# First-pair preparation of the second layer's folded weights: key bias carried as an extra matmul column, new bank placement, reordered GpSimd work

A Trainium2 kernel in raw Bass, reviewed for correctness before it was run.

## The reference

~~~python
import numpy as np
import jax
import jax.numpy as jnp
def _softmax(x, axis=-1):
    return jax.nn.softmax(x, axis=axis)
def _gelu(x):
    return jax.nn.gelu(x, approximate=True)
def _silu(x):
    return jax.nn.silu(x)
def _sigmoid(x):
    return jax.nn.sigmoid(x)
def _layernorm(x, axis=-1, eps=1e-05):
    m = jnp.mean(x, axis=axis, keepdims=True)
    v = jnp.var(x, axis=axis, keepdims=True)
    return (x - m) / jnp.sqrt(v + eps)
def _scatter_add(tgt, idx, src, axis=0):
    return tgt.at[idx].add(src)
def _segment_sum(src, seg, n):
    return jax.ops.segment_sum(src, seg, n)
kernel_name = 'mk_xattn_seq_d2_seqx_r2_f2312b'
def setup_inputs(seed: int=0):
    np.random.seed(seed)
    _w = jnp.asarray
    def _rec_inputs():
        import jax
        import jax.numpy as jnp
        _rk = jax.random.key(seed)
        x = -0.000125 + 0.9999 * jax.random.normal(jax.random.fold_in(_rk, 1), (32, 256, 512), jnp.float32)
        _lenS = 256 - jax.random.randint(jax.random.fold_in(_rk, 7), (32,), 0, max(1, 256 // 4) + 1, jnp.int32)
        _lenS2 = 256 - jax.random.randint(jax.random.fold_in(_rk, 8), (32,), 0, max(1, 256 // 4) + 1, jnp.int32)
        _ctx_512P = jax.random.normal(jax.random.fold_in(_rk, 11), (32, 16, 256), jnp.float32)
        _ctx_512c = jax.random.dirichlet(jax.random.fold_in(_rk, 511), 0.3 * jnp.ones((16,), jnp.float32), (32, 256))
        _ctx_512t = jnp.einsum('bsk,bkd->bsd', _ctx_512c, _ctx_512P)
        _ctx_512t = _ctx_512t * jax.lax.rsqrt(jnp.mean(jnp.square(_ctx_512t)) + 1e-12) * 0.953939
        ctx_512 = 0.000227908 + 0.99994 * (_ctx_512t + 0.3 * jax.random.normal(jax.random.fold_in(_rk, 611), (32, 256, 256), jnp.float32))
        return (x, ctx_512)
    x, ctx_512 = _rec_inputs()
    def _L0_xattn_setup():
        import jax, jax.numpy as jnp
        import numpy as np
        B, T, E = (8, 2048, 512)
        M, L = (128, 256)
        EPS = 1e-06
        key = jax.random.key(seed)
        ks = jax.random.split(key, 5)
        return {'emb': jax.random.normal(ks[0], (B, T, E), dtype=jnp.float32), 'latent': jax.random.normal(ks[1], (B, M, L), dtype=jnp.float32), 'Wq': jax.random.normal(ks[2], (E, E), dtype=jnp.float32) * (1.0 / np.sqrt(E)), 'bq': jnp.zeros((E,), dtype=jnp.float32), 'Wk': jax.random.normal(ks[3], (L, E), dtype=jnp.float32) * (1.0 / np.sqrt(L)), 'bk': jnp.zeros((E,), dtype=jnp.float32), 'Wv': jax.random.normal(ks[4], (L, E), dtype=jnp.float32) * (1.0 / np.sqrt(L)), 'bv': jnp.zeros((E,), dtype=jnp.float32), 'gamma': jnp.ones((E,), dtype=jnp.float32), 'beta': jnp.zeros((E,), dtype=jnp.float32)}
    _L0_xattn_all = _L0_xattn_setup()
    _L0_xattn_in = {k: v for k, v in _L0_xattn_all.items() if k in ('Wq', 'bq', 'Wk', 'bk', 'Wv', 'bv', 'gamma', 'beta')}
    del _L0_xattn_all
    def _L1_xattn_setup():
        import jax, jax.numpy as jnp
        import numpy as np
        QUERY_DIM = 512
        KEY_DIM = 256
        HIDDEN_DIM = 512
        B, LQ, LK = (8, 1024, 1024)
        key = jax.random.key(seed)
        ks = jax.random.split(key, 10)
        s_q = 1.0 / np.sqrt(QUERY_DIM)
        s_k = 1.0 / np.sqrt(KEY_DIM)
        s_h = 1.0 / np.sqrt(HIDDEN_DIM)
        return {'query': jax.random.normal(ks[0], (B, LQ, QUERY_DIM), jnp.float32), 'key': jax.random.normal(ks[1], (B, LK, KEY_DIM), jnp.float32), 'Wq': jax.random.uniform(ks[2], (QUERY_DIM, HIDDEN_DIM), jnp.float32, -s_q, s_q), 'bq': jax.random.uniform(ks[3], (HIDDEN_DIM,), jnp.float32, -s_q, s_q), 'Wk': jax.random.uniform(ks[4], (KEY_DIM, HIDDEN_DIM), jnp.float32, -s_k, s_k), 'bk': jax.random.uniform(ks[5], (HIDDEN_DIM,), jnp.float32, -s_k, s_k), 'Wv': jax.random.uniform(ks[6], (KEY_DIM, HIDDEN_DIM), jnp.float32, -s_k, s_k), 'bv': jax.random.uniform(ks[7], (HIDDEN_DIM,), jnp.float32, -s_k, s_k), 'Wo': jax.random.uniform(ks[8], (HIDDEN_DIM, QUERY_DIM), jnp.float32, -s_h, s_h), 'bo': jax.random.uniform(ks[9], (QUERY_DIM,), jnp.float32, -s_h, s_h)}
    _L1_xattn_all = _L1_xattn_setup()
    _L1_xattn_in = {k: v for k, v in _L1_xattn_all.items() if k in ('Wq', 'bq', 'Wk', 'bk', 'Wv', 'bv', 'Wo', 'bo')}
    del _L1_xattn_all
    return {'x': x, 'ctx_512': ctx_512, 'L0_xattn_Wq': _L0_xattn_in['Wq'], 'L0_xattn_bq': _L0_xattn_in['bq'], 'L0_xattn_Wk': _L0_xattn_in['Wk'], 'L0_xattn_bk': _L0_xattn_in['bk'], 'L0_xattn_Wv': _L0_xattn_in['Wv'], 'L0_xattn_bv': _L0_xattn_in['bv'], 'L0_xattn_gamma': _L0_xattn_in['gamma'], 'L0_xattn_beta': _L0_xattn_in['beta'], 'L1_xattn_Wq': _L1_xattn_in['Wq'], 'L1_xattn_bq': _L1_xattn_in['bq'], 'L1_xattn_Wk': _L1_xattn_in['Wk'], 'L1_xattn_bk': _L1_xattn_in['bk'], 'L1_xattn_Wv': _L1_xattn_in['Wv'], 'L1_xattn_bv': _L1_xattn_in['bv'], 'L1_xattn_Wo': _L1_xattn_in['Wo'], 'L1_xattn_bo': _L1_xattn_in['bo']}
def reference(x, ctx_512, L0_xattn_Wq, L0_xattn_bq, L0_xattn_Wk, L0_xattn_bk, L0_xattn_Wv, L0_xattn_bv, L0_xattn_gamma, L0_xattn_beta, L1_xattn_Wq, L1_xattn_bq, L1_xattn_Wk, L1_xattn_bk, L1_xattn_Wv, L1_xattn_bv, L1_xattn_Wo, L1_xattn_bo):
    import jax
    import jax.numpy as jnp
    def _L0_xattn_ref(emb, latent, Wq, bq, Wk, bk, Wv, bv, gamma, beta):
        import jax, jax.numpy as jnp
        import numpy as np
        B, T, E = (8, 2048, 512)
        M, L = (128, 256)
        EPS = 1e-06
        q = jnp.einsum('bte,ef->btf', emb, Wq) + bq
        k = jnp.einsum('bml,le->bme', latent, Wk) + bk
        v = jnp.einsum('bml,le->bme', latent, Wv) + bv
        scale = 1.0 / jnp.sqrt(jnp.asarray(E, dtype=q.dtype))
        w = jnp.einsum('bte,bme->btm', q, k) * scale
        w = jax.nn.softmax(w, axis=1)
        pred = jnp.einsum('btm,bme->bte', w, v)
        x = pred + emb
        mu = jnp.mean(x, axis=-1, keepdims=True)
        var = jnp.var(x, axis=-1, keepdims=True)
        return (x - mu) * jax.lax.rsqrt(var + EPS) * gamma + beta
    def _L1_xattn_ref(query, key, Wq, bq, Wk, bk, Wv, bv, Wo, bo):
        import jax, jax.numpy as jnp
        import numpy as np
        QUERY_DIM = 512
        KEY_DIM = 256
        HIDDEN_DIM = 512
        B, LQ, LK = (8, 1024, 1024)
        scale = HIDDEN_DIM ** (-0.5)
        Q = jnp.einsum('bqd,dh->bqh', query, Wq) + bq
        K = jnp.einsum('bkd,dh->bkh', key, Wk) + bk
        V = jnp.einsum('bkd,dh->bkh', key, Wv) + bv
        scores = jnp.einsum('bqh,bkh->bqk', Q, K) * scale
        weights = jax.nn.softmax(scores, axis=-1)
        attended = jnp.einsum('bqk,bkh->bqh', weights, V)
        out = jnp.einsum('bqh,hd->bqd', attended, Wo) + bo
        return query + out
    x = _L0_xattn_ref(x, ctx_512, L0_xattn_Wq, L0_xattn_bq, L0_xattn_Wk, L0_xattn_bk, L0_xattn_Wv, L0_xattn_bv, L0_xattn_gamma, L0_xattn_beta)
    x = _L1_xattn_ref(x, ctx_512, L1_xattn_Wq, L1_xattn_bq, L1_xattn_Wk, L1_xattn_bk, L1_xattn_Wv, L1_xattn_bv, L1_xattn_Wo, L1_xattn_bo)
    return x
_drawn_inputs = setup_inputs
def setup_inputs(seed=0):
    import zlib
    import numpy as np
    out = dict(_drawn_inputs(seed))
    spreads = {'L0_xattn_bq': (0.0, 0.8),
     'L0_xattn_bk': (0.0, 0.1),
     'L0_xattn_bv': (0.0, 0.1),
     'L0_xattn_gamma': (1.0, 0.2),
     'L0_xattn_beta': (0.0, 0.1)}
    factors = {'L1_xattn_Wq': 2.779,
     'L1_xattn_bq': 8.0,
     'L1_xattn_Wk': 2.768,
     'L1_xattn_bk': 8.0,
     'L1_xattn_bv': 3.01}
    for name, (base, spread) in spreads.items():
        noise = np.random.default_rng([zlib.crc32(name.encode()), seed]).standard_normal(out[name].shape)
        drawn = base * np.exp(spread * noise) if base else spread * noise
        out[name] = jnp.asarray(drawn.astype(out[name].dtype))
    for name, factor in factors.items():
        out[name] = (out[name] * factor).astype(out[name].dtype)
    return out
~~~

## The kernel before

This version passed the check below.

Parts that the change does not touch are left out, as marked.

~~~python
from contextlib import ExitStack
import concourse.bass as bass
from concourse import mybir
F32 = mybir.dt.float32
F32R = mybir.dt.float32r
ALU = mybir.AluOpType
ACT = mybir.ActivationFunctionType
AX_X = mybir.AxisListType.X
P = 128
BANKS = 8
LOWEST = -3.4028235e38
EPS = 1e-6
FRONT = {"xT", "cT", "y", "s0", "rs", "wc", "pr"}
def tiles(name, n):
    return [(name, k) for k in range(n)]
STEADY = (tiles("xT", 4) + tiles("cT", 2) + tiles("y", 2) + tiles("nT", 4) + tiles("s0", 2)
          + tiles("y1", 2) + [("wc", 0), ("rs", 0), ("wc", 1)] + tiles("s1", 2) + tiles("pr", 2) + tiles("pt", 2)
          + [("pr", 2), ("pc", 0), ("pr", 3), ("pc", 1)] + tiles("out", 4))
PREP0 = [("wqT0", 0)] + tiles("wkT0", 2) + [("wqT0", 1), ("wqT0", 2), ("wqT0", 3)] + tiles("wqk0", 2)
PREP1A = tiles("wqT1", 4) + tiles("wkT1", 2) + tiles("wvT1", 2)
PREP1B = tiles("wqk1", 2)
PREP1C = [("wvo", 0), ("u1", 0), ("c1", 0), ("wvo", 1), ("bo1", 0)]
PREP_BANKS = (7, 3, 4, 0, 1, 2, 5, 6) + (0, 1, 2, 3, 4, 5) + (2, 3, 6, 7) + (3, 1, 0, 6, 7)
def place_banks():
    bank, turn = {}, 0
    for t in STEADY:
        if t[0] == "rs":
            bank[t] = (turn + 4) % BANKS
        else:
            bank[t] = turn % BANKS
            turn += 1
    bank["u0", 0], bank["rb", 0] = 5, 7
    bank.update(zip(PREP0 + PREP1A + PREP1B + PREP1C, PREP_BANKS))
    return bank
BANK = place_banks()
# ... lines 36 to 40 left out
FIRST = insert_after(front_only(STEADY), ("y", 1), tiles("u0", 1) + PREP1A)
FIRST = insert_after(FIRST, ("s0", 0), tiles("rb", 1))
FIRST = insert_after(FIRST, ("s0", 1), PREP1B)
FIRST = insert_after(FIRST, ("pr", 3), PREP1C)
FIRST = PREP0 + FIRST
LATE = (1, 2, 3)
BANK["late", 1], BANK["late", 2], BANK["late", 3] = 5, 0, 4
BEFORE_LAST = [t for t in STEADY if t[0] != "out" or t[1] not in LATE]
LAST = insert_after([t for t in STEADY if t[0] not in FRONT], ("nT", 3), [("late", 1)])
LAST = insert_after(LAST, ("y1", 1), [("late", 2)])
LAST = insert_after(LAST, ("pt", 0), [("late", 3)]) + [("end", 0)]
BANK["end", 0] = 0
class Iteration:
# ... lines 54 to 70 left out
    def fill(self, tile):
        b = BANK[tile]
        def upto(order, end):
            return sum(1 for t in order[:end] if BANK[t] == b)
        if self.j is None and self.known == 0:
# ... lines 76 to 81 left out
def two_cross_attentions(nc, x, ctx, wq0, bq0, wk0, bk0, wv0, bv0, gamma, beta,
                         wq1, bq1, wk1, bk1, wv1, bv1, wo1, bo1, out):
    S, T, D = x.shape
    M, C = ctx.shape[1:]
    PAIRS = S // 2
    KD, KC = D // P, C // P
    J = 2 * T // P
    RT, RM = T // P, M // P
    SCALE = float(D) ** -0.5
# ... lines 91 to 94 left out
    r0_rows = nc.dram_tensor("r0_rows", (J * P,), F32).ap()
    with ExitStack() as whole:
        def sb(name, shape, dt=F32, scope=whole):
            return scope.enter_context(nc.sbuf_tensor(name, shape, dt))
        def pair(name, shape, scope=whole):
            return sb(name + "_hi", shape, F32R, scope), sb(name + "_lo", shape, F32R, scope)
        def sem(name):
            return whole.enter_context(nc.semaphore(name))
        psum = [whole.enter_context(nc.psum_tensor(f"bank{b}", [P, 512], F32)) for b in range(BANKS)]
# ... lines 104 to 112 left out
        WQK = [pair("wqk0", [P, KD, C]), pair("wqk1", [P, KD, C])]
        WV0 = pair("wv0", [P, KC, D])
        WVO = pair("wvo", [P, KC, D])
# ... lines 116 to 119 left out
        XN = [sb("x_even", [P, J, D]), sb("x_odd", [P, J, D])]
# ... lines 121 to 123 left out
        XT = pair("xT", [P, KD, J * P])
        Y = pair("y", [P, KC, J * P])
        E0 = sb("e0", [P, 2, RM, T])
        N = sb("n", [P, J, D])
# ... lines 128 to 130 left out
        RB = sb("rb", [P, J * P])
# ... lines 132 to 138 left out
        CT_odd, CN_odd = pair("cT_odd", [P, KC, J * P]), pair("cn_odd", [P, J, C])
        W = pair("w", [P, 2, RM, T])
        WC = pair("wc", [P, 2, KC, T])
        CT, CN = [CT_even, CT_odd], [CN_even, CN_odd]
        WQT0, WKT0 = XT, [t[:].rearrange("p a (b c) -> p (a b) c", c=C) for t in Y]
        with ExitStack() as stage1:
            wq1_sb = sb("wq1_sb", [P, KD, D], scope=stage1)
            wqT1 = sb("wqT1", [P, KD, D], scope=stage1)
            wk1_sb = sb("wk1_sb", [P, KC, D], scope=stage1)
            wkT1 = sb("wkT1", [P, KD, C], scope=stage1)
            wv1_sb = sb("wv1_sb", [P, KC, D], scope=stage1)
            wvT1 = sb("wvT1", [P, KD, C], scope=stage1)
            wo1_sb = sb("wo1_sb", [P, KD, D], scope=stage1)
            bo1_b = sb("bo1_b", [P, D], scope=stage1)
            bq0_b = sb("bq0_b", [P, D], scope=stage1)
            bk0_b = sb("bk0_b", [P, D], scope=stage1)
            bk1_b = sb("bk1_b", [P, D], scope=stage1)
            betaq = sb("betaq", [P, KD], scope=stage1)
            bq1_col, bk1_col = sb("bq1_col", [P, KD], scope=stage1), sb("bk1_col", [P, KD], scope=stage1)
            dots = [sb(f"dots{n}", [P, KD + KC + 1], scope=stage1) for n in range(2)]
        NT = pair("nT", [P, KD, J * P])
        Y1 = pair("y1", [P, KC, J * P])
        PT = pair("pt", [P, 2, RM, T])
        PC = pair("pc", [P, 2, KC, T])
        E1 = sb("e1", [P, 2, RT, M])
        R = sb("r", [P, J, D])
        r1s, negmx1, neg1, sum1, rinv1 = (sb(n, [P, J]) for n in ("r1s", "negmx1", "neg1", "sum1", "rinv1"))
        stats = sb("stats", [P, J, 6])
        mv = sb("mv", [P, J, 2])
# ... lines 168 to 172 left out
        emptied = [sem(f"emptied{b}") for b in range(BANKS)]
        x_loaded = [sem("x_even_loaded"), sem("x_odd_loaded")]
        ctx_loaded = sem("ctx_loaded")
        last_stored = sem("last_stored")
        ROWS = 4
        rows_in_or_stored = sem("rows_in_or_stored")
        wq0_loaded = [sem(f"wq0_block{k}_loaded") for k in range(KD)]
        wk0_loaded = [sem(f"wk0_block{c}_loaded") for c in range(KC)]
        loaded = {n: sem(f"{n}_loaded") for n in
                  ("wv0", "rows0", "rows1", "cols", "wq1", "wk1", "wv1", "wo1")}
        ident_ready, consts_ready, zeroed = sem("ident_ready"), sem("consts_ready"), sem("zeroed")
        wv0_hi, wv0_ready, gscale_ready = sem("wv0_rounded"), sem("wv0_ready"), sem("gscale_ready")
        dots_ready, u_ready, c_ready = sem("dots_ready"), sem("u_ready"), sem("c_ready")
        betaq_products, betaq_ready = sem("betaq_products"), sem("betaq_ready")
        bq1_complete, bq1_loaded = sem("bq1_complete"), sem("bq1_loaded")
        bvwo_ready, beta_added = sem("bvwo_ready"), sem("beta_added_to_bo")
        prep_hi, first_hi = sem("prep_hi"), sem("first_weights_hi")
        hi = {n: sem(f"{n}_hi_ready") for n in ("xT", "cT", "cn", "y", "w", "wc", "nT", "y1", "pt", "pc")}
        cn_lo, w_lo_added = sem("cn_lo_ready"), sem("w_lo_added")
# ... lines 192 to 202 left out
        block = whole.enter_context(nc.Block())
        def at(tile):
            return psum[BANK[tile]]
        def wait_filled(eng, it, name, k=0):
            eng.wait_ge(filled[BANK[name, k]], it.fill((name, k)))
        def wait_emptied(eng, it, name, k=0):
            eng.wait_ge(emptied[BANK[name, k]], it.fill((name, k)))
        before_last = Iteration(PAIRS, PAIRS - 1)
        def probs0(b, mt):
# ... lines 212 to 222 left out
        def _(sp):
# ... lines 224 to 227 left out
            def rows_of(t, start):
                return t[bass.ds(start, J * P), :].rearrange("(j p) d -> p j d", p=P)
            def by_partition(v):
                return v.rearrange("(k p) -> p k", p=P)
            sp.dma_start(wq0_sb[:, 0, :], wq0[0:P, :]).then_inc(wq0_loaded[0], 16)
            for c in range(KC):
                sp.dma_start(wk0_sb[:, c, :], wk0[c * P:(c + 1) * P, :]).then_inc(wk0_loaded[c], 16)
            for k in range(1, KD):
                sp.dma_start(wq0_sb[:, k, :], wq0[k * P:(k + 1) * P, :]).then_inc(wq0_loaded[k], 16)
            for t, v in ((bq0_b, bq0), (bk0_b, bk0)):
                sp.dma_start(t[:], v.partition_broadcast(P)).then_inc(loaded["rows0"], 16)
            sp.dma_start(XN[0][:], rows_of(x_rows, 0)).then_inc(x_loaded[0], 16)
            sp.dma_start(ctxn[:], rows_of(ctx_rows, 0)).then_inc(ctx_loaded, 16)
            sp.dma_start(wv0_sb[:], wv0.rearrange("(k p) e -> p k e", p=P)).then_inc(loaded["wv0"], 16)
            for t, v in ((bv0_b, bv0), (gamma_b, gamma), (beta_b, beta), (bo1_b, bo1)):
                sp.dma_start(t[:], v.partition_broadcast(P)).then_inc(rows_in_or_stored, 16)
            sp.dma_start(wq1_sb[:], wq1.rearrange("(k p) e -> p k e", p=P)).then_inc(loaded["wq1"], 16)
            sp.dma_start(bk1_b[:], bk1.partition_broadcast(P)).then_inc(loaded["rows1"], 16)
            with nc.allow_non_contiguous_dma("two vectors, one element per partition"):
                for t, v in ((gamma_col, gamma), (bv1_col, bv1)):
                    sp.dma_start(t[:], by_partition(v)).then_inc(loaded["cols"], 16)
            sp.dma_start(wk1_sb[:], wk1.rearrange("(k p) e -> p k e", p=P)).then_inc(loaded["wk1"], 16)
            sp.dma_start(wv1_sb[:], wv1.rearrange("(k p) e -> p k e", p=P)).then_inc(loaded["wv1"], 16)
            with nc.allow_non_contiguous_dma("two vectors, one element per partition"):
                for t, v in ((bq1_col, bq1), (bk1_col, bk1)):
                    sp.dma_start(t[:], by_partition(v)).then_inc(bq1_loaded, 16)
            def write_r0(ready, spread_before):
                sp.wait_ge(r0s_ready, ready)
                if spread_before is not None:
                    sp.wait_ge(rb_loaded, spread_before)
                sp.dma_start(r0_rows.rearrange("(p j) -> p j", p=P), r0s[:]).then_inc(r0_written, 16)
            def spread_r0(written, biased):
                sp.wait_ge(r0_written, written)
                sp.wait_ge(x_biased, biased)
                sp.dma_start(RB[:], r0_rows.partition_broadcast(P)).then_inc(rb_loaded, 16)
            def iteration(it):
                if it.more:
# ... lines 265 to 275 left out
                if it.more:
# ... lines 277 to 280 left out
                    if not it.back:
                        sp.dma_start(wo1_sb[:], wo1.rearrange("(k p) e -> p k e", p=P)).then_inc(loaded["wo1"], 16)
                    sp.wait_ge(filled[BANK["cT", KC - 1]], cT_filled)
                    sp.wait_ge(cn_lo, cn_cut)
                    sp.dma_start(ctxn[:], rows_of(ctx_rows, upcoming)).then_inc(ctx_loaded, 16)
                    write_r0(r0_made, r0_spread)
                    spread_r0(r0_in_rows, rb_free)
                if it.back and not it.before_last and not it.last:
                    for j in range(J):
                        sp.wait_ge(emptied[BANK["out", j]], out_made[j])
                    sp.dma_start(rows_of(out_rows, finished), R[:]).then_inc(rows_in_or_stored, 16)
                if it.last:
                    for j in range(J):
                        wait_emptied(sp, *((it, "late", j) if j in LATE else (before_last, "out", j)))
                    sp.dma_start(rows_of(out_rows, (PAIRS - 2) * J * P), R[:]).then_inc(rows_in_or_stored, 16)
                    for j in range(J - 1):
# ... lines 297 to 308 left out
        def _(pe):
            def begin(it, name, k=0):
                n = it.fill((name, k))
                if it.j is not None or n > 1:
                    pe.wait_ge(emptied[BANK[name, k]], n - 1)
                return at((name, k))
            def end(mm, name, k=0):
                mm.then_inc(filled[BANK[name, k]], 1)
            def passes(w, m):
                return ((w[0], m[0]), (w[0], m[1]), (w[1], m[0]))
            def product(dst, terms, last=True, first=True):
                for n, (w, m) in enumerate(terms):
                    mm = pe.matmul(dst, w, m, start=first and n == 0, stop=last and n == len(terms) - 1)
                return mm
            def transposes(it, name, k, blocks):
                dst = begin(it, name, k)
                for n, src in enumerate(blocks):
                    mm = pe.transpose(dst[:, n * P:(n + 1) * P], src, ident[:])
                end(mm, name, k)
            def weight_product(it, L, wqT, wkT, k):
                g, h = divmod(k, 2)
                dst = begin(it, f"wqk{L}", g) if h == 0 else at((f"wqk{L}", g))
                for e in range(KD):
                    mm = pe.matmul(dst[:, h * C:(h + 1) * C], wqT[:, e, k * P:(k + 1) * P], wkT[:, e, :],
                                   start=e == 0, stop=e == KD - 1)
                if h == 1:
                    end(mm, f"wqk{L}", g)
            def spread(it, name, columns):
                transposes(it, name, 0, [columns[:, k:k + 1].to_broadcast([P, P]) for k in range(KD)])
            def transpose_kv(it, name, w, arrived):
                pe.wait_ge(arrived, 16)
                for g in range(2):
                    transposes(it, name, g, [w[:, c, e * P:(e + 1) * P]
                                             for e in (2 * g, 2 * g + 1) for c in range(KC)])
            def warm_up(bank, times):
                for _ in range(times):
                    pe.matmul(psum[bank][:], ones_r[:], ones_r[:, 0:1].to_broadcast([P, 512]), start=True, stop=True)
# ... lines 346 to 393 left out
            def spread_u0(it):
                pe.wait_ge(u_ready, 1)
                spread(it, "u0", terms[0])
            def prepare1a(it):
                pe.wait_ge(loaded["wq1"], 16)
                for e in range(KD):
                    transposes(it, "wqT1", e, [wq1_sb[:, k, e * P:(e + 1) * P] for k in range(KD)])
                transpose_kv(it, "wkT1", wk1_sb, loaded["wk1"])
                transpose_kv(it, "wvT1", wv1_sb, loaded["wv1"])
            def prepare1b(it):
                for e in range(KD):
                    wait_emptied(pe, it, "wqT1", e)
                for g in range(2):
                    wait_emptied(pe, it, "wkT1", g)
                for k in range(KD):
                    weight_product(it, 1, wqT1, wkT1, k)
            def column_products1(it):
                pe.wait_ge(bq1_complete, 1)
                dst = begin(it, "c1")
                weights = [wkT1[:, e, c * P:(c + 1) * P] for c in range(KC) for e in range(KD)]
                weights += [bk1_col[:, e:e + 1].to_broadcast([P, P]) for e in range(KD)]
                for n, w in enumerate(weights):
                    c, e = divmod(n, KD)
                    mm = pe.matmul(dst[:, c:c + 1], w, betaq[:, e:e + 1], start=e == 0, stop=e == KD - 1)
                    if n < len(weights) - 1:
                        yield
                end(mm, "c1")
                yield
            def prepare1c(it):
                for g in range(2):
                    wait_emptied(pe, it, "wvT1", g)
                pe.wait_ge(loaded["wo1"], 16)
                dst = begin(it, "wvo", 0)
                end(product(dst[:], [(wvT1[:, h, 0:P], wo1_sb[:, h, :]) for h in range(KD)]), "wvo", 0)
                pe.wait_ge(u_ready, 2)
                spread(it, "u1", terms[1])
                dst = begin(it, "wvo", 1)
                small = None
                for h in range(KD):
                    mm = pe.matmul(dst[:], wvT1[:, h, P:2 * P], wo1_sb[:, h, :], start=h == 0, stop=h == KD - 1)
                    if h == KD - 1:
                        end(mm, "wvo", 1)
                    small = small or column_products1(it)
                    for _ in range(KC + 1):
# ... lines 438 to 449 left out
            def transpose_n(it):
                pe.wait_ge(n_ready, it.times(J, 0))
                for k in range(KD):
                    transposes(it, "nT", k, [N[:, j, k * P:(k + 1) * P] for j in range(J)])
            def project(it, name, source, wqk, src):
                for c in range(KC):
                    dst = begin(it, name, c)
# ... lines 457 to 463 left out
            def spread_first_r0(it):
                pe.wait_ge(r0s_ready, 1)
                spread(it, "rb", r0s)
            def scores0(it, blocks=range(2)):
                ct = CT[it.parity]
                if blocks[0] == 0:
# ... lines 470 to 633 left out
        def _(act):
            def round_bank(it, name, k, dst, bias=None):
# ... lines 636 to 638 left out
                else:
                    i = act.activation(dst, at((name, k))[:], ACT.Copy)
                i.then_inc(hi[name] if name in hi else prep_hi, 1)
            def copy_bank(it, name, k, dst):
                wait_filled(act, it, name, k)
                act.activation(dst, at((name, k))[:], ACT.Copy).then_inc(emptied[BANK[name, k]], 1)
            def two(t, g):
                return t[:, 2 * g:2 * g + 2, :].rearrange("p k c -> p (k c)")
            def round_weights(it, L, k, scale):
                g, h = divmod(k, 2)
                wait_filled(act, it, f"wqk{L}", g)
                act.activation(WQK[L][0][:, k, :], at((f"wqk{L}", g))[:, h * C:(h + 1) * C], ACT.Copy,
                               scale=scale).then_inc(prep_hi, 1)
            def prepare0(it):
                def round_wq0(k):
                    wait_filled(act, it, "wqT0", k)
                    act.activation(WQT0[0][:, :, k * P:(k + 1) * P],
                                   at(("wqT0", k))[:].rearrange("p (e d) -> p e d", e=KD), ACT.Copy)\
                       .then_inc(first_hi, 1)
                round_wq0(0)
                for g in range(2):
                    wait_filled(act, it, "wkT0", g)
                    act.activation(two(WKT0[0], g), at(("wkT0", g))[:], ACT.Copy).then_inc(first_hi, 1)
                for k in range(1, KD):
                    round_wq0(k)
                for k in range(KD):
                    round_weights(it, 0, k, SCALE)
            def prepare1a(it):
                for e in range(KD):
                    copy_bank(it, "wqT1", e, wqT1[:, e, :])
                for g in range(2):
                    copy_bank(it, "wkT1", g, two(wkT1, g))
                for g in range(2):
                    copy_bank(it, "wvT1", g, two(wvT1, g))
            def prepare1b(it, blocks):
                act.wait_ge(gscale_ready, 1)
                for k in blocks:
                    round_weights(it, 1, k, gscale[:, k:k + 1])
            def cut_v0(it):
                act.wait_ge(loaded["wv0"], 16)
                act.activation(WV0[0][:], wv0_sb[:], ACT.Copy).then_inc(wv0_hi, 1)
            def beta_terms(it, blocks):
                for e in blocks:
                    act.wait_ge(betaq_products, e + 1)
                    act.activation(N[:, e, :], N[:, e, :], ACT.Copy,
                                   accum_out=betaq[:, e:e + 1]).then_inc(betaq_ready, 1)
            def bv_wo(it, blocks):
                act.wait_ge(loaded["wo1"], 16)
                act.wait_ge(loaded["cols"], 16 * 2)
                act.wait_ge(u_ready, 1)
                for h in blocks:
                    act.activation(bvwo[:, h, :], wo1_sb[:, h, :], ACT.Copy,
                                   scale=bv1_col[:, h:h + 1]).then_inc(bvwo_ready, 1)
            def finish_first(it):
                prepare1b(it, (0, 1))
# ... lines 694 to 714 left out
            def weights0(it):
                for b in range(2):
                    act.wait_ge(rinv0_ready, it.times(2, b + 1))
                    for mt in range(RM):
                        q = b * RM + mt
                        act.activation(W[0][:, b, mt, :], probs0(b, mt), ACT.Copy,
                                       scale=rinv0[:, q:q + 1]).then_inc(hi["w"], 1)
            def softmax1(it):
                for b in range(2):
# ... lines 724 to 819 left out
        def _(dve):
# ... lines 821 to 841 left out
            def dot(dst, a, b, scratch, part=None):
# ... lines 843 to 847 left out
                i.then_inc(dots_ready, 1)
            def dots_done():
                dve.wait_ge(dots_ready, counted["dots"])
            def wq_bk(L, wq, bk, blocks):
                for k in blocks:
                    dot(dots[L][:, k:k + 1], wq[:, k, :], bk[:], N)
            def wk_bq(L, wk, bq, bk, scratch):
# ... lines 855 to 857 left out
                dots_done()
                dve.tensor_scalar(ccol[L], dots[L][:, KD:], SCALE, None, ALU.mult).then_inc(c_ready, 1)
            def prepare0(it):
                def cut_wq0(k):
                    dve.wait_ge(first_hi, k + 3 if k else 1)
                    part = slice(k * P, (k + 1) * P)
                    dve.tensor_tensor(WQT0[1][:, :, part], at(("wqT0", k))[:].rearrange("p (e d) -> p e d", e=KD),
                                      WQT0[0][:, :, part].bitcast(F32), ALU.subtract)\
                       .then_inc(emptied[BANK["wqT0", k]], 1)
                cut_wq0(0)
                for g in range(2):
                    dve.wait_ge(first_hi, 2 + g)
                    dve.tensor_tensor(WKT0[1][:, 2 * g:2 * g + 2, :],
                                      at(("wkT0", g))[:].rearrange("p (k c) -> p k c", c=C),
                                      WKT0[0][:, 2 * g:2 * g + 2, :].bitcast(F32), ALU.subtract)\
                       .then_inc(emptied[BANK["wkT0", g]], 1)
                for k in range(1, KD):
                    cut_wq0(k)
                dve.wait_ge(loaded["rows0"], 16 * 2)
                for c in range(KC):
                    dve.wait_ge(wk0_loaded[c], 16)
                wk_bq(0, wk0_sb, bq0_b, bk0_b, N)
                low_wqk(it, 0, lambda k: SCALE)
            def row_terms0(it):
# ... lines 882 to 884 left out
                dots_done()
                dve.tensor_scalar(terms[0][:, :KD], dots[0][:, :KD], SCALE, None, ALU.mult).then_inc(u_ready, 1)
            def prepare1a(it):
                dve.wait_ge(loaded["cols"], 16 * 2)
                dve.tensor_scalar(gscale[:], gamma_col[:], SCALE, None, ALU.mult).then_inc(gscale_ready, 1)
                dve.wait_ge(rows_in_or_stored, 16 * ROWS)
                dve.tensor_tensor(bo1_b[:], bo1_b[:], beta_b[:], ALU.add).then_inc(beta_added, 1)
            def cut_v0(it):
                dve.wait_ge(wv0_hi, 1)
                dve.tensor_tensor(WV0[1][:], wv0_sb[:], WV0[0][:].bitcast(F32), ALU.subtract).then_inc(wv0_ready, 1)
            def row_terms1(it, blocks):
                dve.wait_ge(loaded["wq1"], 16)
                dve.wait_ge(loaded["rows1"], 16)
                for k in blocks:
                    dot(dots[1][:, k:k + 1], wq1_sb[:, k, :], bk1_b[:], (wk0_sb, wv0_sb)[k // 2], k % 2)
                if blocks[-1] < KD - 1:
                    return
                dots_done()
                dve.wait_ge(gscale_ready, 1)
                dve.tensor_tensor(terms[1][:, :KD], dots[1][:, :KD], gscale[:], ALU.mult).then_inc(u_ready, 1)
            def prepare1b(it, g):
                low_wqk(it, 1, lambda k: gscale[:, k:k + 1], (g,))
            def complete_bq1():
                dve.wait_ge(betaq_ready, KD)
                dve.wait_ge(bq1_loaded, 16 * 2)
                dve.tensor_tensor(betaq[:], bq1_col[:], betaq[:], ALU.add).then_inc(bq1_complete, 1)
            def column_terms1(it):
                wait_filled(dve, it, "c1")
                dve.tensor_scalar(ccol[1], at(("c1", 0))[:, 0:KC + 1], SCALE, None, ALU.mult)\
                   .then_inc(emptied[BANK["c1", 0]], 1)
            def finish_beta(it):
                dve.wait_ge(beta_added, 1)
                wait_filled(dve, it, "bo1")
                dve.tensor_tensor(beta_b[:], at(("bo1", 0))[:], bo1_b[:], ALU.add)\
                   .then_inc(emptied[BANK["bo1", 0]], 1)
            def low_wvo(it, c):
                low_weights(it, "wvo", c, [[h[:, c, :] for h in WVO]], [at(("wvo", c))[:]], [1.0])
# ... lines 922 to 960 left out
            def normalise0(it):
# ... lines 962 to 965 left out
                for b in range(2):
                    for mt in range(RM):
# ... lines 968 to 970 left out
                        i = dve.scalar_tensor_tensor(W[1][:, b, mt, :], probs0(b, mt), rinv0[:, q:q + 1],
                                                     W[0][:, b, mt, :].bitcast(F32), ALU.mult, ALU.subtract)
                    i.then_inc(emptied[BANK["s0", b]], 1)
            def output(it, j, name="out", pair_of=None):
                wait_filled(dve, it, name, j)
                dve.wait_ge(resid_ready, (pair_of or it).times(J, j + 1 - J))
                r = residual_of(pair_of or it)
                dve.scalar_tensor_tensor(r[:, j, :], at((name, j))[:], rinv1[:, j:j + 1], r[:, j, :],
                                         ALU.mult, ALU.add).then_inc(emptied[BANK[name, j]], 1)
            def last_output(it):
                r = residual_of(it)
                for tile, cols in ((("out", J - 1), slice(0, D // 2)), (("end", 0), slice(D // 2, D))):
                    wait_filled(dve, it, *tile)
                    dve.wait_ge(resid_ready, it.times(J, 0))
                    dve.scalar_tensor_tensor(r[:, J - 1, cols], at(tile)[:, cols], rinv1[:, J - 1:J],
                                             r[:, J - 1, cols], ALU.mult, ALU.add).then_inc(emptied[BANK[tile]], 1)
            def norm_and_output(it):
                xn = XN[it.parity]
                def add(j):
                    wait_filled(dve, it, "pr", j)
                    dve.wait_ge(x_biased, it.times(J, j + 1))
                    dve.tensor_tensor(xn[:, j, :], at(("pr", j))[:], xn[:, j, :], ALU.add)\
                       .then_inc(emptied[BANK["pr", j]], 1)
                def statistics(j):
                    wait_emptied(dve, it, "pr", j)
# ... lines 996 to 1002 left out
                def normalise(j):
                    dve.wait_ge(rstd_ready, it.times(2, j // RT + 1))
                    dve.tensor_scalar(N[:, j, :], xn[:, j, :], mv[:, j, 0:1], rstd[:, j:j + 1], ALU.subtract,
                                      ALU.mult).then_inc(n_ready, 1)
                def cut_pc(b):
                    low(it, "pc", b, halves(PC[1], b), halves(PC[0], b), per=2, back=1)
                def cut_pt(b):
                    low(it, "pt", b, halves(PT[1], b), halves(PT[0], b), per=2, back=1)
                if it.front:
                    add(0)
                    statistics(0)
                    if not it.back:
                        row_terms1(it, (3,))
                    add(1)
                if it.back:
                    cut_pt(0)
                    cut_pt(1)
                    if it.last:
                        output(it, 3, "late", before_last)
                if it.front:
                    statistics(1)
                if it.back:
# ... lines 1025 to 1035 left out
                if it.before_last:
                    add(3)
                    dve.wait_ge(rstd_ready, it.times(2, 1))
                    dve.scalar_tensor_tensor(shift[:], mv[:, 0:RT, 0], -1.0, rstd[:, 0:RT], ALU.mult,
                                             ALU.mult).then_inc(shift_ready, 1)
                    statistics(3)
                    dve.wait_ge(stats_ready, it.times(J, J))
# ... lines 1043 to 1089 left out
            def iteration(it):
# ... lines 1091 to 1109 left out
                if it.back:
                    for k in range(KD):
                        low(it, "nT", k, NT[1][:, k, :], NT[0][:, k, :], per=KD, back=1)
                if it.last:
                    output(it, 1, "late", before_last)
                if it.front:
                    maxima0(it)
                    normalise0(it)
                if begin_it:
                    row_terms1(it, (0,))
                    prepare1b(it, 0)
                    low(it, "wc", 0, halves(WC[1], 0), halves(WC[0], 0), per=2)
                if it.back:
                    for c in range(KC):
                        low(it, "y1", c, Y1[1][:, c, :], Y1[0][:, c, :], bias=ccol[1][:, c:c + 1], per=KC, back=1)
                if it.front:
                    wait_filled(dve, it, "rs")
                    for j in range(J):
                        q = slice(j * P, (j + 1) * P)
                        i = dve.tensor_tensor_reduce(halves(E0, 0)[:, q], at(("rs", 0))[:, q], ident[:], 1.0, 0.0,
                                                     ALU.mult, ALU.add, rs[:, j:j + 1])
                    i.then_inc(emptied[BANK["rs", 0]], 1)
                    if begin_it:
                        prepare1b(it, 1)
                    for b in range(1 if begin_it else 0, 2):
                        low(it, "wc", b, halves(WC[1], b), halves(WC[0], b), per=2)
                if begin_it:
                    row_terms1(it, (1, 2))
                if it.back:
                    maxima1(it)
                if it.last:
                    output(it, 2, "late", before_last)
                norm_and_output(it)
            run(dve, iteration)
        @block.gpsimd
        def _(pool):
            pool.memset(ones_r[:].bitcast(F32), 1.0).then_inc(consts_ready, 1)
# ... lines 1147 to 1156 left out
            def beta_products():
                pool.wait_ge(rows_in_or_stored, 16 * ROWS)
                pool.wait_ge(dots_ready, KD + KC + 1)
                for e in range(KD):
                    wait_emptied(pool, Iteration(PAIRS, 0), "wqT1", e)
                    pool.tensor_tensor(N[:, e, :], wqT1[:, e, :], beta_b[:], ALU.mult).then_inc(betaq_products, 1)
            def bv_wo_sum(half):
                pool.wait_ge(bvwo_ready, KD + 2 - half)
                pool.tensor_tensor(bvwo[:, 0:half, :], bvwo[:, 0:half, :], bvwo[:, half:2 * half, :],
                                   ALU.add).then_inc(bvwo_ready, 1)
            def rstd_of(it, b):
                pool.wait_ge(var_ready, it.times(2, b + 1))
                q = slice(b * RT, (b + 1) * RT)
                pool.tensor_tensor(rstd[:, q], var_eps[:, q], minus_half[:, q], ALU.pow).then_inc(rstd_ready, 1)
            def row_products(it, blocks, back):
                for j in blocks:
                    pool.wait_ge(n_ready, it.times(J, max(j, blocks[-1]) + 1 - back * J))
                    if j >= 2:
                        pool.wait_ge(r1_ready, it.times(J, j - 1 - back * J))
                    pool.tensor_tensor(prod[j % 2][:], N[:, j, :], u_b[1][:], ALU.mult).then_inc(prod_ready, 1)
            def next_column_products(it, blocks=range(J)):
                if it.j is None and it.known == 0:
                    wait_emptied(pool, it, "u0")
# ... lines 1180 to 1193 left out
            def scale_n(it):
# ... lines 1195 to 1197 left out
                for j in range(J):
                    pool.wait_ge(n_ready, it.times(J, j + 1 - J))
                    pool.tensor_tensor(r[:, j, :], N[:, j, :], gamma_b[:], ALU.mult).then_inc(scaled_ready, 1)
            def add_beta(it, blocks):
                r = residual_of(it)
                for j in blocks:
                    pool.wait_ge(scaled_ready, it.times(J, j + 1 - J))
                    pool.tensor_tensor(r[:, j, :], r[:, j, :], beta_b[:], ALU.add).then_inc(resid_ready, 1)
            def iteration(it):
# ... lines 1207 to 1219 left out
                if it.front:
                    add_w_lo(it)
                if begin_it:
                    next_column_products(it, range(J))
                if it.back:
                    add_beta(it, range(J))
                if it.front:
                    add_bias(it)
                if it.front:
                    if begin_it:
                        bv_wo_sum(2)
                    rstd_of(it, 0)
                    if begin_it:
                        bv_wo_sum(1)
                        wait_emptied(pool, it, "u1")
                    if not it.before_last:
                        row_products(it, (0, 1), 0)
                    rstd_of(it, 1)
            def guarded(it):
                if it.j is None and it.known == 0:
                    iteration(it)
                    wait_emptied(pool, it, "bo1")
                else:
                    iteration(it)
            run(pool, guarded)
_INS = ['x', 'ctx_512', 'L0_xattn_Wq', 'L0_xattn_bq', 'L0_xattn_Wk', 'L0_xattn_bk', 'L0_xattn_Wv', 'L0_xattn_bv',
        'L0_xattn_gamma', 'L0_xattn_beta', 'L1_xattn_Wq', 'L1_xattn_bq', 'L1_xattn_Wk', 'L1_xattn_bk',
        'L1_xattn_Wv', 'L1_xattn_bv', 'L1_xattn_Wo', 'L1_xattn_bo']
def kernel(**inputs):
# ... lines 1249 to 1254 left out
    for name in _INS:
        a = _np.ascontiguousarray(inputs[name])
        arrays[f"in_{name}_dram"] = a
        args.append(nc.dram_tensor(f"in_{name}_dram", a.shape, _mybir.dt.from_np(a.dtype), kind="ExternalInput").ap())
    args.append(nc.dram_tensor("out_0_dram", inputs['x'].shape, _mybir.dt.float32, kind="ExternalOutput").ap())
# ... lines 1260 to 1263 left out
~~~

## The change

The row term Wq1·bk1 was formed by four Vector-engine dot products against a broadcast copy of bk1. The change stores bk1 as column C of the transposed Wk1, so each Wq1·Wk1ᵀ block yields its row term as column 256 of the same matmul group. Each of the four blocks then needs its own PSUM bank, and banks 2 and 3 are added for the last two. GpSimd also computes both halves of rstd earlier in the first pair, and the second bv·Wo sum moves to the end.

~~~diff
--- before.py
+++ after.py
@@ -17,11 +17,11 @@
           + tiles("y1", 2) + [("wc", 0), ("rs", 0), ("wc", 1)] + tiles("s1", 2) + tiles("pr", 2) + tiles("pt", 2)
           + [("pr", 2), ("pc", 0), ("pr", 3), ("pc", 1)] + tiles("out", 4))
 PREP0 = [("wqT0", 0)] + tiles("wkT0", 2) + [("wqT0", 1), ("wqT0", 2), ("wqT0", 3)] + tiles("wqk0", 2)
 PREP1A = tiles("wqT1", 4) + tiles("wkT1", 2) + tiles("wvT1", 2)
-PREP1B = tiles("wqk1", 2)
+PREP1B = tiles("wqk1", 4)
 PREP1C = [("wvo", 0), ("u1", 0), ("c1", 0), ("wvo", 1), ("bo1", 0)]
-PREP_BANKS = (7, 3, 4, 0, 1, 2, 5, 6) + (0, 1, 2, 3, 4, 5) + (2, 3, 6, 7) + (3, 1, 0, 6, 7)
+PREP_BANKS = (7, 3, 4, 0, 1, 2, 5, 6) + (0, 1, 2, 3, 4, 5) + (2, 3) + (6, 7, 2, 3) + (3, 1, 0, 6, 7)
 def place_banks():
     bank, turn = {}, 0
     for t in STEADY:
         if t[0] == "rs":
@@ -144,19 +144,18 @@
         with ExitStack() as stage1:
             wq1_sb = sb("wq1_sb", [P, KD, D], scope=stage1)
             wqT1 = sb("wqT1", [P, KD, D], scope=stage1)
             wk1_sb = sb("wk1_sb", [P, KC, D], scope=stage1)
-            wkT1 = sb("wkT1", [P, KD, C], scope=stage1)
+            wkT1 = sb("wkT1_bk1", [P, KD, C + 16], scope=stage1)
             wv1_sb = sb("wv1_sb", [P, KC, D], scope=stage1)
             wvT1 = sb("wvT1", [P, KD, C], scope=stage1)
             wo1_sb = sb("wo1_sb", [P, KD, D], scope=stage1)
             bo1_b = sb("bo1_b", [P, D], scope=stage1)
             bq0_b = sb("bq0_b", [P, D], scope=stage1)
             bk0_b = sb("bk0_b", [P, D], scope=stage1)
-            bk1_b = sb("bk1_b", [P, D], scope=stage1)
             betaq = sb("betaq", [P, KD], scope=stage1)
-            bq1_col, bk1_col = sb("bq1_col", [P, KD], scope=stage1), sb("bk1_col", [P, KD], scope=stage1)
-            dots = [sb(f"dots{n}", [P, KD + KC + 1], scope=stage1) for n in range(2)]
+            bq1_col = sb("bq1_col", [P, KD], scope=stage1)
+            dots = [sb("dots0", [P, KD + KC + 1], scope=stage1)]
         NT = pair("nT", [P, KD, J * P])
         Y1 = pair("y1", [P, KC, J * P])
         PT = pair("pt", [P, 2, RM, T])
         PC = pair("pc", [P, 2, KC, T])
@@ -178,9 +177,9 @@
         rows_in_or_stored = sem("rows_in_or_stored")
         wq0_loaded = [sem(f"wq0_block{k}_loaded") for k in range(KD)]
         wk0_loaded = [sem(f"wk0_block{c}_loaded") for c in range(KC)]
         loaded = {n: sem(f"{n}_loaded") for n in
-                  ("wv0", "rows0", "rows1", "cols", "wq1", "wk1", "wv1", "wo1")}
+                  ("wv0", "rows0", "bk1", "cols", "wq1", "wk1", "wv1", "wo1")}
         ident_ready, consts_ready, zeroed = sem("ident_ready"), sem("consts_ready"), sem("zeroed")
         wv0_hi, wv0_ready, gscale_ready = sem("wv0_rounded"), sem("wv0_ready"), sem("gscale_ready")
         dots_ready, u_ready, c_ready = sem("dots_ready"), sem("u_ready"), sem("c_ready")
         betaq_products, betaq_ready = sem("betaq_products"), sem("betaq_ready")
@@ -241,17 +240,16 @@
             sp.dma_start(wv0_sb[:], wv0.rearrange("(k p) e -> p k e", p=P)).then_inc(loaded["wv0"], 16)
             for t, v in ((bv0_b, bv0), (gamma_b, gamma), (beta_b, beta), (bo1_b, bo1)):
                 sp.dma_start(t[:], v.partition_broadcast(P)).then_inc(rows_in_or_stored, 16)
             sp.dma_start(wq1_sb[:], wq1.rearrange("(k p) e -> p k e", p=P)).then_inc(loaded["wq1"], 16)
-            sp.dma_start(bk1_b[:], bk1.partition_broadcast(P)).then_inc(loaded["rows1"], 16)
             with nc.allow_non_contiguous_dma("two vectors, one element per partition"):
                 for t, v in ((gamma_col, gamma), (bv1_col, bv1)):
                     sp.dma_start(t[:], by_partition(v)).then_inc(loaded["cols"], 16)
             sp.dma_start(wk1_sb[:], wk1.rearrange("(k p) e -> p k e", p=P)).then_inc(loaded["wk1"], 16)
             sp.dma_start(wv1_sb[:], wv1.rearrange("(k p) e -> p k e", p=P)).then_inc(loaded["wv1"], 16)
             with nc.allow_non_contiguous_dma("two vectors, one element per partition"):
-                for t, v in ((bq1_col, bq1), (bk1_col, bk1)):
-                    sp.dma_start(t[:], by_partition(v)).then_inc(bq1_loaded, 16)
+                sp.dma_start(wkT1[:, :, C], by_partition(bk1)).then_inc(loaded["bk1"], 16)
+                sp.dma_start(bq1_col[:], by_partition(bq1)).then_inc(bq1_loaded, 16)
             def write_r0(ready, spread_before):
                 sp.wait_ge(r0s_ready, ready)
                 if spread_before is not None:
                     sp.wait_ge(rb_loaded, spread_before)
@@ -324,16 +322,12 @@
                 dst = begin(it, name, k)
                 for n, src in enumerate(blocks):
                     mm = pe.transpose(dst[:, n * P:(n + 1) * P], src, ident[:])
                 end(mm, name, k)
-            def weight_product(it, L, wqT, wkT, k):
-                g, h = divmod(k, 2)
-                dst = begin(it, f"wqk{L}", g) if h == 0 else at((f"wqk{L}", g))
-                for e in range(KD):
-                    mm = pe.matmul(dst[:, h * C:(h + 1) * C], wqT[:, e, k * P:(k + 1) * P], wkT[:, e, :],
-                                   start=e == 0, stop=e == KD - 1)
-                if h == 1:
-                    end(mm, f"wqk{L}", g)
+            def weight_product(it, k):
+                dst = begin(it, "wqk1", k)
+                end(product(dst[:, 0:C + 1], [(wqT1[:, e, k * P:(k + 1) * P], wkT1[:, e, 0:C + 1]) for e in range(KD)]),
+                    "wqk1", k)
             def spread(it, name, columns):
                 transposes(it, name, 0, [columns[:, k:k + 1].to_broadcast([P, P]) for k in range(KD)])
             def transpose_kv(it, name, w, arrived):
                 pe.wait_ge(arrived, 16)
@@ -404,15 +398,16 @@
                 for e in range(KD):
                     wait_emptied(pe, it, "wqT1", e)
                 for g in range(2):
                     wait_emptied(pe, it, "wkT1", g)
+                pe.wait_ge(loaded["bk1"], 16)
                 for k in range(KD):
-                    weight_product(it, 1, wqT1, wkT1, k)
+                    weight_product(it, k)
             def column_products1(it):
                 pe.wait_ge(bq1_complete, 1)
                 dst = begin(it, "c1")
                 weights = [wkT1[:, e, c * P:(c + 1) * P] for c in range(KC) for e in range(KD)]
-                weights += [bk1_col[:, e:e + 1].to_broadcast([P, P]) for e in range(KD)]
+                weights += [wkT1[:, e, C:C + 1].to_broadcast([P, P]) for e in range(KD)]
                 for n, w in enumerate(weights):
                     c, e = divmod(n, KD)
                     mm = pe.matmul(dst[:, c:c + 1], w, betaq[:, e:e + 1], start=e == 0, stop=e == KD - 1)
                     if n < len(weights) - 1:
@@ -424,9 +419,9 @@
                     wait_emptied(pe, it, "wvT1", g)
                 pe.wait_ge(loaded["wo1"], 16)
                 dst = begin(it, "wvo", 0)
                 end(product(dst[:], [(wvT1[:, h, 0:P], wo1_sb[:, h, :]) for h in range(KD)]), "wvo", 0)
-                pe.wait_ge(u_ready, 2)
+                pe.wait_ge(u_ready, 1 + KD)
                 spread(it, "u1", terms[1])
                 dst = begin(it, "wvo", 1)
                 small = None
                 for h in range(KD):
@@ -644,9 +639,9 @@
                 act.activation(dst, at((name, k))[:], ACT.Copy).then_inc(emptied[BANK[name, k]], 1)
             def two(t, g):
                 return t[:, 2 * g:2 * g + 2, :].rearrange("p k c -> p (k c)")
             def round_weights(it, L, k, scale):
-                g, h = divmod(k, 2)
+                g, h = divmod(k, 2) if L == 0 else (k, 0)
                 wait_filled(act, it, f"wqk{L}", g)
                 act.activation(WQK[L][0][:, k, :], at((f"wqk{L}", g))[:, h * C:(h + 1) * C], ACT.Copy,
                                scale=scale).then_inc(prep_hi, 1)
             def prepare0(it):
@@ -666,9 +661,11 @@
             def prepare1a(it):
                 for e in range(KD):
                     copy_bank(it, "wqT1", e, wqT1[:, e, :])
                 for g in range(2):
-                    copy_bank(it, "wkT1", g, two(wkT1, g))
+                    wait_filled(act, it, "wkT1", g)
+                    act.activation(wkT1[:, 2 * g:2 * g + 2, 0:C], at(("wkT1", g))[:].rearrange("p (k c) -> p k c", c=C),
+                                   ACT.Copy).then_inc(emptied[BANK["wkT1", g]], 1)
                 for g in range(2):
                     copy_bank(it, "wvT1", g, two(wvT1, g))
             def prepare1b(it, blocks):
                 act.wait_ge(gscale_ready, 1)
@@ -891,23 +888,17 @@
                 dve.tensor_tensor(bo1_b[:], bo1_b[:], beta_b[:], ALU.add).then_inc(beta_added, 1)
             def cut_v0(it):
                 dve.wait_ge(wv0_hi, 1)
                 dve.tensor_tensor(WV0[1][:], wv0_sb[:], WV0[0][:].bitcast(F32), ALU.subtract).then_inc(wv0_ready, 1)
-            def row_terms1(it, blocks):
-                dve.wait_ge(loaded["wq1"], 16)
-                dve.wait_ge(loaded["rows1"], 16)
-                for k in blocks:
-                    dot(dots[1][:, k:k + 1], wq1_sb[:, k, :], bk1_b[:], (wk0_sb, wv0_sb)[k // 2], k % 2)
-                if blocks[-1] < KD - 1:
-                    return
-                dots_done()
-                dve.wait_ge(gscale_ready, 1)
-                dve.tensor_tensor(terms[1][:, :KD], dots[1][:, :KD], gscale[:], ALU.mult).then_inc(u_ready, 1)
             def prepare1b(it, g):
-                low_wqk(it, 1, lambda k: gscale[:, k:k + 1], (g,))
+                for k in (2 * g, 2 * g + 1):
+                    bank, scale = at(("wqk1", k)), gscale[:, k:k + 1]
+                    dve.wait_ge(prep_hi, counted["prep"] + 1)
+                    dve.tensor_scalar(terms[1][:, k:k + 1], bank[:, C:C + 1], scale, None, ALU.mult).then_inc(u_ready, 1)
+                    low_weights(it, "wqk1", k, [[h[:, k, :] for h in WQK[1]]], [bank[:, 0:C]], [scale])
             def complete_bq1():
                 dve.wait_ge(betaq_ready, KD)
-                dve.wait_ge(bq1_loaded, 16 * 2)
+                dve.wait_ge(bq1_loaded, 16)
                 dve.tensor_tensor(betaq[:], bq1_col[:], betaq[:], ALU.add).then_inc(bq1_complete, 1)
             def column_terms1(it):
                 wait_filled(dve, it, "c1")
                 dve.tensor_scalar(ccol[1], at(("c1", 0))[:, 0:KC + 1], SCALE, None, ALU.mult)\
@@ -1010,10 +1001,8 @@
                     low(it, "pt", b, halves(PT[1], b), halves(PT[0], b), per=2, back=1)
                 if it.front:
                     add(0)
                     statistics(0)
-                    if not it.back:
-                        row_terms1(it, (3,))
                     add(1)
                 if it.back:
                     cut_pt(0)
                     cut_pt(1)
@@ -1115,9 +1104,8 @@
                 if it.front:
                     maxima0(it)
                     normalise0(it)
                 if begin_it:
-                    row_terms1(it, (0,))
                     prepare1b(it, 0)
                     low(it, "wc", 0, halves(WC[1], 0), halves(WC[0], 0), per=2)
                 if it.back:
                     for c in range(KC):
@@ -1132,10 +1120,8 @@
                     if begin_it:
                         prepare1b(it, 1)
                     for b in range(1 if begin_it else 0, 2):
                         low(it, "wc", b, halves(WC[1], b), halves(WC[0], b), per=2)
-                if begin_it:
-                    row_terms1(it, (1, 2))
                 if it.back:
                     maxima1(it)
                 if it.last:
                     output(it, 2, "late", before_last)
@@ -1225,17 +1211,19 @@
                     add_beta(it, range(J))
                 if it.front:
                     add_bias(it)
                 if it.front:
+                    rstd_of(it, 0)
                     if begin_it:
                         bv_wo_sum(2)
-                    rstd_of(it, 0)
-                    if begin_it:
-                        bv_wo_sum(1)
+                        rstd_of(it, 1)
                         wait_emptied(pool, it, "u1")
                     if not it.before_last:
                         row_products(it, (0, 1), 0)
-                    rstd_of(it, 1)
+                    if begin_it:
+                        bv_wo_sum(1)
+                    else:
+                        rstd_of(it, 1)
             def guarded(it):
                 if it.j is None and it.known == 0:
                     iteration(it)
                     wait_emptied(pool, it, "bo1")
~~~

## The check

The check is the build for the chip, then a run in the instruction-level simulator with its race detector on. The run must end, and the outputs must be finite and agree with the reference within bounds. The ways it can end:

A. it passes
B. a data race: two accesses to the same memory (SBUF, PSUM or DRAM) that nothing orders, a PSUM bank conflict among them
C. a semaphore race: a wait that different increments can meet, or an increment or clear that is not ordered with a wait and can change what the wait sees
D. deadlock or hang: instructions wait on each other for ever, whether the build finds the cycle, the simulator stops, or the run times out
E. NaN or inf turns up in an output or on the way
F. wrong values: finite, but they differ from the reference by more than the check allows
G. a read of memory that was never written or still holds another tile's data, or an access out of bounds
H. the build refuses the kernel: no space, an operand or instruction that the hardware rules do not allow, or a check of the builder such as low-precision accumulation
I. the chip stops the program with an error

## The review, before the run

**Bank order.** `PREP_BANKS` zips 8+8+4+5 tiles with 8+6+2+4+5 banks, so the lengths agree. `wqk1` 0..3 land on 6, 7, 2, 3. The first-pair order per bank becomes:
- bank 2: `xT2, wqT1 2, wvT1 0, wqk1 2, pr3`
- bank 3: `xT3, wqT1 3, wvT1 1, wqk1 3, wvo0`
- bank 6: `y0, wqk1 0, wvo1`
- bank 7: `y1, rb, wqk1 1, bo1`

The new PE waits on banks 2 and 3 are for ScalarE's `wvT1` copies. These directly follow the `wkT1` copies that PE already awaits, so they add no cycle. `pr3` and `wvo0` then wait for DVE's `prepare1b(it, 1)`. That runs before the second `wc` cut, hence before DVE needs any `pr`. `fill` counts from the lists, so later counts shift with them.

**Readiness of `WQK[1]`.** The `begin` of `pr3`, `wvo0`, `wvo1` and `bo1` each waits for the preceding `wqk1` tile to be emptied. PE has therefore seen all four low parts before the next pair, even if an unseen wait names only tiles 0 and 1.

**Semaphore counts.**
- `u_ready`: 1 from `row_terms0` plus 4 from `prepare1b` gives 5, matching `1 + KD`. The ScalarE and `spread_u0` waits of 1 still hold.
- `prep_hi`: 4 from `wqk0`, so block 0 of `wqk1` waits for 5. This assumes the unseen `low_weights` adds one to `counted["prep"]` per block.
- `dots_ready` now ends at 7, which is the wait in `beta_products`.
- `bq1_loaded` gets 16 and is awaited at 16. `loaded["bk1"]` gets 16, and PE awaits it before both uses of column C.

**DVE read of column C.** The `prep_hi` wait orders it after ScalarE's rounding of the same bank. ScalarE waited for `filled` and `gscale_ready`, so both PSUM and `gscale` are covered. The bank is released by the later `low_weights` instruction on the same queue.

**`wkT1` layout.** ScalarE writes `0:C` and the DMA writes column C, so the bytes are disjoint. The passing version already interleaves strided accesses this way: `round_wq0` writes one block while `cut_wq0` reads another. Columns 257..271 are never read. `by_partition(bk1)` puts bk1[e·128+p] at `[p, e]`, matching the contraction index of `wqT1[:, e, ...]`. Column 256 is therefore exactly Wq1·bk1, scaled by `gscale` as before. The strided DMA is inside `allow_non_contiguous_dma`.

**Matmul shape.** 257 fp32 outputs occupy 1028 bytes, inside the 2 KiB bank limit given on the Trainium skill's PSUM page. Each bank holds one accumulation group, so its start flag cannot disturb another. Odd fp32 widths already occur (N=1 in `column_products1`).

**Stage-1 overlay.** Stage 1 shrinks from about 49.3 KB to 47.4 KB per partition. NT, Y1, PT, PC and E1 fill 45,056 bytes and R reaches 53,248, so `stats`, `mv` and the small vectors still lie beyond stage 1. Several boundaries move by 256 bytes: the `wkT1` tail falls under PT, `wv1_sb` under PT low, `wvT1` under PC, `wo1_sb` under E1, and `bq0_b` under R. All those writers run in the second pair, after PE's later fills or after GpSimd's wait for `bo1`.

**GpSimd order.** Pairs after the first keep their old order. In the first pair, `rstd_of(it, 1)` needs `var_ready` 2, hence `pr2` and `pr3`, and PE issues both before `PREP1C`. `x_biased` is complete by then. `bv_wo_sum(1)` now follows `row_products`, which needs `u1` and two normalised blocks. PE issues `u1` before `bo1`, so this closes unless DVE runs `finish_beta` before its statistics or first normalisations, or waits on `prod_ready` there. That code is not shown, but such placements would stall the older order badly.

**Least trust:** the GpSimd reorder against the unseen tail of `norm_and_output`. Next is any unseen `warm_up` on bank 2 or 3.

A 76%, B 6%, C 2%, D 8%, E 1%, F 2%, G 2%, H 3%, I 0%.

Forecast: A.

## The result

The version passed the check. It also gave the right result on a Trainium2 chip.

## An earlier try

An earlier version of this change failed with a data race:

~~~text
PsumBankConflict: PSUM bank conflict (core 0): DVE READ(bank6) and the earlier Activation READ(bank6) both use PSUM bank 6, partitions 0-31, and nothing orders them: the earlier instruction is Activation instruction #39 and engine DVE is only synchronized with Activation instructions through #38. Two engines may not access one 2048-byte PSUM bank within the same 32-partition quadrant at the same time, reads included and whether or not their bytes overlap (here partitions 0-127 on Activation and 0-127 on DVE): the bank is one single-ported RAM per partition and the hardware does not arbitrate. On trn2 the NEFF runs to completion and NRT reports TRAINIUM_NC_ERROR_TYPE_PSUM_COLLISION (NRT_EXEC_COMPLETED_WITH_ERR, code 1004), a colliding read can return corrupted data and a colliding Activation or DVE write is mostly dropped; measured for every pairing of a PE write, an Activation read or write and a DVE read or write in one block, clean across quadrants and across banks. Order the two with a semaphore wait, or put them on different banks. (neuron-cc's scheduler fences such pairs, in a pass concourse does not run; Tile serializes the accesses to each PSUM bank.)
[cut]
~~~

From that version to this one:

~~~diff
--- before.py
+++ after.py
@@ -886,19 +886,19 @@
                 dve.tensor_scalar(gscale[:], gamma_col[:], SCALE, None, ALU.mult).then_inc(gscale_ready, 1)
                 dve.wait_ge(rows_in_or_stored, 16 * ROWS)
                 dve.tensor_tensor(bo1_b[:], bo1_b[:], beta_b[:], ALU.add).then_inc(beta_added, 1)
             def cut_v0(it):
                 dve.wait_ge(wv0_hi, 1)
                 dve.tensor_tensor(WV0[1][:], wv0_sb[:], WV0[0][:].bitcast(F32), ALU.subtract).then_inc(wv0_ready, 1)
             def prepare1b(it, g):
                 for k in (2 * g, 2 * g + 1):
                     bank, scale = at(("wqk1", k)), gscale[:, k:k + 1]
-                    wait_filled(dve, it, "wqk1", k)
+                    dve.wait_ge(prep_hi, counted["prep"] + 1)
                     dve.tensor_scalar(terms[1][:, k:k + 1], bank[:, C:C + 1], scale, None, ALU.mult).then_inc(u_ready, 1)
                     low_weights(it, "wqk1", k, [[h[:, k, :] for h in WQK[1]]], [bank[:, 0:C]], [scale])
             def complete_bq1():
                 dve.wait_ge(betaq_ready, KD)
                 dve.wait_ge(bq1_loaded, 16)
                 dve.tensor_tensor(betaq[:], bq1_col[:], betaq[:], ALU.add).then_inc(bq1_complete, 1)
             def column_terms1(it):
                 wait_filled(dve, it, "c1")
                 dve.tensor_scalar(ccol[1], at(("c1", 0))[:, 0:KC + 1], SCALE, None, ALU.mult)\
~~~

## Which parts matter

Each of these was run through the same check:

- the change without its part at lines 428 to 670 (from `pe.wait_ge(u_ready, 2)`) of the kernel before: was refused by the build ("AssertionError: activation free size mismatch: AP[0] has 544 elements per partition, AP[1] has 512 elements per partition /   line 215, in run: iteration(Iteration(PAIRS, 0)) /   line 776, in iteration: prepare1a(it)")

## Why

**Two readers of one PSUM bank.** This place decided between the failed try and the passing version.
- Once a `wqk1` block is filled, ScalarE reads columns `0:C` in `round_weights`. VectorE reads column `C`, then `bank[:, 0:C]` inside `low_weights`.
- The earlier try began VectorE's part with `wait_filled(dve, it, "wqk1", k)`. ScalarE's `round_weights` waits for that same fill, so the two reads were unordered siblings.
- The tool reported "DVE READ(bank6) and the earlier Activation READ(bank6)", with VectorE "only synchronized with Activation instructions through #38" against #39. Among the `wqk1` blocks, bank 6 holds `wqk1` 0. The message names no tile.
- The passing line is `dve.wait_ge(prep_hi, counted["prep"] + 1)`. ScalarE raises `prep_hi` on completion of its rounding, so VectorE follows that read.
- The four `wqk0` blocks raise `prep_hi` to 4, so `wqk1` block k needs 5 + k. This holds if `low_weights`, which is left out, adds one to `counted["prep"]` per block. The pass is consistent with that.

**The per-partition scale.** The removed `row_terms1` waited for `gscale_ready` itself. The new read of `gscale[:, k:k + 1]` has no such wait of its own. ScalarE's `prepare1b` has `act.wait_ge(gscale_ready, 1)` before the rounding, so the `prep_hi` wait covers `gscale` too.

**Layout of `wkT1`.** Its rows are now 272 wide.
- The run without lines 428 to 670 was refused: "AP[0] has 544 elements per partition, AP[1] has 512". That is 2·272 against a full bank of 512. The new copy into `wkT1[:, 2 * g:2 * g + 2, 0:C]` is therefore needed.
- It also leaves column `C` to the DMA of bk1. TensorE waits with `pe.wait_ge(loaded["bk1"], 16)` before the first product. Columns 257 to 271 are not read.
- That removed part also held two other edits, which the build error hides. With the old `divmod(k, 2)`, block 1 would read columns 256 to 511 of block 0's bank, where block 0's products write only column 256. With `pe.wait_ge(u_ready, 2)`, that wait would cover just one of the four row-term columns; the order of the others before `spread` would rest on `begin(it, "wvo", 0)` just ahead of it, which waits for bank 3 to be emptied of `wqk1` 3. Neither was run alone.

**Counts.** `u_ready` reaches 1 + 4, and TensorE waits for `1 + KD` = 5. `bq1_loaded` receives one DMA and is awaited at 16. Leaving the old 32 would hang `complete_bq1` (not run).

**Banks.** `wqk1` 0 to 3 take banks 6, 7, 2 and 3. On bank 2, `wqk1` 2 follows `wvT1` 0, which ScalarE empties at the end of `prepare1a` without needing a later TensorE tile. `pr` 3 then waits for `prepare1b(it, 1)`, which stands before `norm_and_output` on VectorE. Bank 3 works the same way, with `wvo` 0 behind `wqk1` 3. Each block has one accumulation group of 257 fp32 columns, 1028 bytes of a 2048-byte bank.

**GpSimd order.** In the first pair `rstd_of(it, 1)` now comes before the wait for `u1`, and `bv_wo_sum(1)` comes last. The run ended, so no cycle arises.

**Not settled.** No run shows whether the GpSimd reorder or the choice of banks 2 and 3 was needed. The body of `low_weights`, most of `finish_first` and the tail of `norm_and_output` are left out.

## On a chip

This version gave the right result on a Trainium2 chip, so its values are confirmed for that run; no timing is shown. The tool message for the earlier try says such a bank conflict lets the NEFF run to completion with code 1004, and the Trainium skill's PSUM page adds that colliding reads near the edge of the overlap can return wrong data with no error raised. A correct run on a chip therefore does not replace the ordering check.

## The review in hindsight

The forecast was right. The deciding step was "The `prep_hi` wait orders it after ScalarE's rounding of the same bank", together with the note that ScalarE had already waited for `filled` and `gscale_ready`. The earlier try confirms it: with the fill wait in that place, the race detector stopped the run on bank 6.

The review also stated openly that the count rests on `low_weights` adding one per block, which is left out above.

One small flaw is real. The per-bank lists called "first-pair order" leave out the `PREP0` tiles. `wqT0` 3 is on bank 2, `wkT0` 0 on bank 3, `wqk0` 1 on bank 6 and `wqT0` 0 on bank 7, all of them first, because `FIRST = PREP0 + FIRST`. They come before every changed tile, so the conclusion stands, but absolute fill counts taken from those lists would be one short.

"Least trust" went to the GpSimd reorder. The place where the shown evidence had a failure was VectorE's new read of the bank, which the review had closed correctly.

## What to carry to other kernels

When a second engine gets a new read of a PSUM bank, find every other reader of that bank. Waiting for the producer's fill does not order two readers, and the Trainium skill's PSUM page counts read against read, on disjoint columns too, as a collision. Make the second reader wait on a semaphore that the first reader raises on completion. When a tile's row is padded, search for every access that flattens or copies whole rows, since its element count changes, as 544 against 512 did here.
